# A change to a kernel

A Trainium2 kernel in raw Bass. Each change is traced through the code before it is run; then its result is given, and at the end why.

## The inputs

From the reference program:

~~~python
kernel_name = 'mk_early_fusion_d1_tok_img768_r4_7f7ecd'
~~~

The reference program's inputs, by name, type and shape:

~~~text
x: float32 [16, 3, 224, 224]
txt: float32 [16, 512, 192]
L0_tok_W: float32 [192, 768]
L0_tok_b: float32 [192]
L0_attn_W_in: float32 [192, 902]
L0_attn_conv_w: float32 [512, 4]
L0_attn_conv_b: float32 [512]
L0_attn_dt_bias: float32 [6]
L0_attn_A_log: float32 [6]
L0_attn_D: float32 [6]
L0_attn_norm_w: float32 [384]
L0_attn_W_out: float32 [384, 192]
L0_ffn_Ws: float32 [192, 9]
L0_ffn_bs: float32 [9]
L0_ffn_W1: float32 [9, 192, 768]
L0_ffn_b1: float32 [9, 768]
L0_ffn_W2: float32 [9, 768, 192]
L0_ffn_b2: float32 [9, 192]
~~~

## The kernel

This version passes the check below. Parts that the changes do not touch are left out, as marked.

~~~python
import numpy as np
from contextlib import ExitStack
import concourse.bass as bass
from concourse import mybir
TIMES = 16
N_PATCH = 196
N_TEXT = 512
POSITIONS = N_PATCH + N_TEXT
D = 192
DK0 = 128
DK1 = D - DK0
P = 128
POS_TILE = P // TIMES
GT = 3
GROUPS = -(-POSITIONS // (POS_TILE * GT))
TILES = GROUPS * GT
TOKENS = POSITIONS * TIMES
ROWS = TILES * P
D_INNER = 384
HEADS = 6
HEADDIM = 64
D_STATE = 64
PIX = 768
EXPERTS = 9
D_FF = 768
FCH = D_FF // P
SLOT_TILES = TOKENS // P + EXPERTS
# ... lines 28 to 30 left out
X_SCALE = 2.0 ** 10
PK = 2 * D
E_ROWS = DK1 + 2
class Group:
    def __init__(self, j, r, cycle=2):
        self.j, self.r, self.cycle = j, r, cycle
        self.par = r % 2
    @property
    def n(self):
        return self.j * self.cycle + self.r
    def shift(self, d):
        q = self.r + d
        return Group(self.j + q // self.cycle, q % self.cycle, self.cycle)
# ... lines 44 to 49 left out
class Chain:
    def __init__(self, eng, sem, n, per):
        self.eng, self.sem, self.n, self.per, self.k = eng, sem, n, per, 0
    def step(self, ins):
        self.k += 1
        ins.then_inc(self.sem, 1)
    def sync(self):
        at_least(self.eng, self.sem, self.n * self.per + self.k)
    def link(self, ins):
        self.step(ins)
        self.sync()
    def done(self):
        assert self.k == self.per, (self.k, self.per)
def build_kernel(nc, x, txt, tok_W, tok_b, W_in, conv_w, conv_b, dt_bias, A_log, D_skip, norm_w, W_out,
                 Ws, bs, W1, b1, W2, b2, out):
    f32, bf16, f16, i32 = mybir.dt.float32, mybir.dt.bfloat16, mybir.dt.float16, mybir.dt.int32
    ALU, ACT, AX = mybir.AluOpType, mybir.ActivationFunctionType, mybir.AxisListType
    h_rows = nc.dram_tensor("h_rows", (ROWS, D), f32).ap()
# ... lines 68 to 71 left out
    with ctx:
# ... lines 73 to 83 left out
        ones = sb("ones", [P, P])
# ... lines 85 to 92 left out
        magnitude, magnitude_all, bits, scale, inverse = [sb(n, [P, 4]) for n in
                                                          ("magnitude", "magnitude_all", "bits", "scale", "inverse")]
        inv_h, inv_out, g_scale, neg_inv_out, inv_logit, inv_in, inv_in2 = [
            sb(n, [P, 1]) for n in ("inv_h", "inv_out", "g_scale", "neg_inv_out", "inv_logit", "inv_in", "inv_in2")]
        sizes, sizes2 = sb("sizes", [P, EXPERTS + 1]), sb("sizes2", [P, EXPERTS + 1])
        g_scale_row = sb("g_scale_row", [2, P], f16)
# ... lines 99 to 116 left out
        b1_in, b1_hi, b1_lo = sb("b1_in", [P, B1C]), sb("b1_hi", [P, B1C], f16), sb("b1_lo", [P, B1C], f16)
        B2P = EXPERTS * D // B2R
        b2_in, b2_hi, b2_lo = sb("b2_in", [B2P, B2R]), sb("b2_hi", [B2P, B2R], f16), sb("b2_lo", [B2P, B2R], f16)
        HALF = 8 * 224
        RB = 2 * 3 * 14
        ET = N_PATCH // 2
# ... lines 123 to 137 left out
        arena = sb("arena", [P, ARENA])
        stage = arena[:, 0:STAGE]
        XTW = RB * 14
        XT = [[arena[:, STAGE + (2 * r + u) * XTW:STAGE + (2 * r + u + 1) * XTW] for u in range(2)] for r in range(2)]
        patch_WT = arena[:, STAGE + 4 * XTW:STAGE + 4 * XTW + 6 * D].rearrange("p (c i d) -> p c i d", c=3, i=2)
        class Area:
            def __init__(self, at=0):
                self.at = at
            def take(self, size, parts=P):
                a = arena[0:parts, self.at:self.at + size]
                self.at += size
                assert self.at <= ARENA, self.at
# ... lines 150 to 163 stand in the diff
        rows = [k3(r, ROW_W) for r in rows_flat]
        rows_h = [k3(r.bitcast(f16), 2 * ROW_W) for r in rows_flat]
        n32 = k3(ar.take(GT * D), D)
        nAC = ar.take(GT * P).bitcast(f16).rearrange("p (a k t) -> p a k t", a=2, k=GT)
        nD = ar.take(GT * P // 2).bitcast(f16).rearrange("p (k t) -> p k t", k=GT)
        nE = ar.take(GT * P // 2).bitcast(f16).rearrange("p (k t) -> p k t", k=GT)
        decay_in = ar.take(GT * HEADS * TIMES)
        decay = ar.take(GT * HEADS * TIMES)
        G_m = k3(ar.take(GT * P), P)
        M_all = ar.take(GT * HEADS * P).rearrange("p (k h t) -> p k h t", k=GT, h=HEADS)
# ... lines 174 to 203 left out
        seg0, count, before, total_e, tiles_e, tile_end, slot0 = [rt.take(EXPERTS) for _ in range(7)]
# ... lines 205 to 208 left out
        SL = SLOT_TILES
        sums, = [rt.take(2 * SL)]
        row_f, empty, time_f, past = rt.take(SL), rt.take(SL), rt.take(SL), rt.take(SL * EXPERTS).rearrange("p (i e) -> p i e", e=EXPERTS)
# ... lines 212 to 230 left out
        ps = ctx.enter_context(nc.psum_tensor("ps", [P, 8, 512], f32))
# ... lines 232 to 236 left out
        ld_b = sem("ld_b")
        mx_v = sem("mx_v")
        mx_done = sem("mx_done")
        sc_v = sem("sc_v")
        sc_g = sem("sc_g")
        cv_hi = sem("cv_hi")
        cv_lo = sem("cv_lo")
        bias_v = sem("bias_v")
        ld_pix = sems("ld_pix", 2)
        txt_copied = sem("txt_copied")
        pad_zeroed = sem("pad_zeroed")
# ... lines 248 to 255 left out
        pix_ev_a = sem("pix_ev_a")
        pix_ev_v = sem("pix_ev_v")
        emb_mm = sem("emb_mm")
        emb_v = sem("emb_v")
        st_emb = sems("st_emb", 2)
# ... lines 261 to 324 left out
        two_mm = sem("two_mm")
        mix_c = sem("mix_c")
        mix_done = sem("mix_done")
        block = ctx.enter_context(nc.Block())
# ... lines 329 to 335 stand in the diff
        MX_FIRST, MX_V = 8, 13
        SC_ROUTER, SC_ALL = 18, 29
        DT_LINKS = 9 + LOG1P_TERMS - 1
        RT_COUNT, RT_SLOT = 16, 35
        SM_LINKS = 8
        WP_BANKS = ((0, 5), (5, 5), (10, 4))
        T2_BANK = (2, 3, 4)
        Y_BANK = (7, 6, 7)
        O_BANK, O_COL = (1, 1, 0), (0, D, 0)
        def pix_move(group, u, q, w0, nw_):
            src = ps[:, 1 + 3 * u + q, 0:nw_ * RB].rearrange("p (w r) -> p w r", r=RB)
            dst = XT[group.par][u].rearrange("p (r w) -> p w r", w=14)[:, w0:w0 + nw_]
            return dst, src
        def valid(group, total=GROUPS):
            n = group.n
            return not isinstance(n, int) or 0 <= n < total
        LOOP0, LOOP1 = 6, 28
        SLOT_LOOP0, SLOT_LOOP1 = 4, 92
        def pipeline(eng, step, first=-1, loop0=LOOP0, loop1=LOOP1, last=GROUPS + 3, cycle=2):
            for n in range(first, loop0):
                step(Group(n // cycle, n % cycle, cycle))
            with eng.Fori(loop0 // cycle, loop1 // cycle) as j:
                for r in range(cycle):
# ... lines 359 to 365 stand in the diff
                between()
# ... lines 367 to 375 stand in the diff
            pipeline(eng, step, -2, SLOT_LOOP0, SLOT_LOOP1, SLOT_TILES + 1, 4)
        def slot_valid(group):
            return valid(group, SLOT_TILES)
        def form_M(eng, k):
            g = G_m[:, k, :].rearrange("p (n j) -> p n j", j=TIMES).unsqueeze(1).to_broadcast([P, HEADS, POS_TILE, TIMES])
            d = decay.rearrange("p (k h j) -> p k h j", k=GT, h=HEADS)[:, k].unsqueeze(2).to_broadcast([P, HEADS, POS_TILE, TIMES])
            return eng.tensor_tensor(M_all[:, k].rearrange("p h (n j) -> p h n j", j=TIMES), g, d, ALU.mult)
        @block.sync
        def _(sp):
            sp.dma_start(patch_W, tok_W.rearrange("(a p) k -> p a k", a=2)).then_inc(ld_pw, 16)
            sp.dma_start(pix[0], x_blocks[0:RB, 0:HALF]).then_inc(ld_pix[0], 16)
            sp.dma_start(pix[1], x_blocks[0:RB, HALF:2 * HALF]).then_inc(ld_pix[1], 16)
            def load_pix(group):
                for u in range(2):
# ... lines 390 to 393 left out
                    sp.dma_start(pix[u], x_blocks[bass.ds(row0, RB), u * HALF:(u + 1) * HALF]).then_inc(ld_pix[u], 16)
            def load_stage(e):
                one = lambda ap: ap[bass.ds(e, 1)].rearrange("a p f -> p (a f)") if len(ap.shape) == 3 else ap[bass.ds(e, 1)]
                sp.dma_start(stage[:, 0:D_FF], one(W1[:, 0:DK0, :])).then_inc(ld_stage, 16)
                for i in range(2):
                    sp.dma_start(stage[i * DK1:(i + 1) * DK1, D_FF:2 * D_FF], one(W1[:, DK0:D, :])).then_inc(ld_stage, 16)
# ... lines 400 to 403 left out
            def patch_step(s):
# ... lines 405 to 407 left out
                if valid(prv, 8):
                    for b in range(2):
                        entry = prv.n * 2 + b
                        if not isinstance(entry, int):
                            entry = sp.snap(entry)
                        at_least(sp, emb_v, 2 * prv.n + b + 1)
                        sp.dma_start(emb_rows[:, bass.ds(entry, 1)], hp[b].unsqueeze(1)).then_inc(st_emb[b], 16)
                e = s.shift(1).n
                if not isinstance(e, int):
# ... lines 417 to 427 stand in the diff
                    row0 = sp.snap(row0)
                return dst, row0, s
            def load_h(group):
                dst, row0, s = load_rows(h_in[group.par], group, ld_h)
                at_least(sp, x32_done, group.n - 1)
                sp.dma_start(dst, h_rows[bass.ds(row0, GT * P), :].rearrange("(k p) d -> p k d", p=P)).then_inc(ld_h[group.par], 16)
            def load_res(group):
                dst, row0, s = load_rows(rows[group.par][:, :, D:2 * D], group, ld_res)
                at_least(sp, st_rows[group.par], 16 * group.j)
                sp.dma_start(dst, h_rows[bass.ds(row0, GT * P), :].rearrange("(k p) d -> p k d", p=P)).then_inc(ld_res[group.par], 16)
            def store_rows(group):
# ... lines 439 to 442 left out
                sp.dma_start(ffn_rows[bass.ds(row0, GT * P), :].rearrange("(k p) d -> p k d", p=P), rows[group.par]).then_inc(st_rows[group.par], 16)
            def step(group):
                if valid(group.shift(2)):
                    load_h(group.shift(2))
                if valid(group.shift(-3)):
                    store_rows(group.shift(-3))
                if valid(group.shift(-1)):
                    load_res(group.shift(-1))
                e = split_of(group)
                if e is not None:
                    if e + 1 < EXPERTS:
                        sp.wait_ge(cv_hi, e + 1)
                        sp.wait_ge(cv_lo, e + 1)
                        load_stage(e + 1)
                if e == 1:
                    sp.wait_ge(bias_v, 4)
                    for r, (one, two) in enumerate(((b1_hi, b2_hi), (b1_lo, b2_lo))):
                        sp.dma_start(b1_rows[r].rearrange("(p c) -> p c", c=B1C), one[:, :]).then_inc(st_b, 16)
                        sp.dma_start(b2_rows[r].rearrange("(p c) -> p c", c=B2R), two[:, :]).then_inc(st_b, 16)
# ... lines 462 to 468 stand in the diff
        @block.gpsimd
        def _(pool):
            pool.memset(zeros, 0.0).then_inc(prep_g, 1)
            pool.memset(ident[:, :], 0.0).then_inc(prep_g, 1)
# ... lines 473 to 480 left out
            pool.dma_start(h_rows[TOKENS:ROWS, :].rearrange("(p a) d -> p (a d)", p=96),
                           zeros[0:96, :]).then_inc(pad_zeroed, 16)
            blocks = [[-TIMES, POS_TILE], [0, TIMES]]
            up_blocks = [[TIMES, POS_TILE], [0, TIMES]]
            pool.affine_select(out=later[:, :], in_=later[:, :], compare_op=ALU.is_gt, fill=0.0, base=0,
# ... lines 486 to 488 left out
            pool.wait_ge(prep_g, 9)
            pool.affine_select(out=later[:, :], in_=later[:, :], compare_op=ALU.is_ge, fill=0.0, base=TIMES - 1,
                               pattern=up_blocks, channel_multiplier=-1).then_inc(prep_g, 1)
            pool.affine_select(out=causal[:, :], in_=causal[:, :], compare_op=ALU.is_ge, fill=0.0, base=0,
# ... lines 493 to 506 stand in the diff
                settle(pool, settled_g)
                neg, shift, mean = {id(rs1): (neg1, shift1, mv1), id(rs2): (neg2, shift2, mv2), id(rsy): (None, None, None)}[id(dst)]
                tmp = {id(rs1): var1, id(rs2): var2, id(rsy): ms}[id(dst)]
                ch.link(pool.tensor_scalar(tmp, src, scale / times ** 2, EPS / times ** 2, ALU.mult, ALU.add))
# ... lines 511 to 520 left out
            def step(group):
                nxt, prv, pp = group.shift(1), group.shift(-1), group.shift(-2)
                if valid(prv):
                    at_least(pool, dec_done, prv.n + 1)
                    at_least(pool, Gm_done, prv.n + 1)
                    at_least(pool, y_mm, 3 * prv.n)
                    form_M(pool, 1).then_inc(M_g, 1)
                if valid(nxt):
                    at_least(pool, x32_done, nxt.n)
                if valid(nxt):
                    power(mv1.rearrange("p (k s) -> p s k", s=2)[:, 1, :], rs1, ln1_p, nxt, 1.0, ln1_c, 6 * (nxt.n + 1), X_SCALE)
                if valid(prv):
                    form_M(pool, 2).then_inc(M_g, 1)
                if valid(nxt):
                    at_least(pool, xhi_done, nxt.n + 1)
                    lo_parts(xn_h, xn32).then_inc(xlo_done, 1)
                if valid(pp):
                    at_least(pool, n32_done, pp.n)
                if valid(pp):
                    power(mv2.rearrange("p (k s) -> p s k", s=2)[:, 1, :], rs2, ln2_p, pp, 1.0, ln2_c, 6 * (pp.n + 1), X_SCALE)
                if valid(pp):
                    at_least(pool, nhi_done, pp.n + 1)
                    lo_parts(rows_h[pp.par], n32).then_inc(nlo_done, 1)
                if valid(prv):
                    power(ssq, rsy, rsy_c, prv, 1.0 / D_INNER, sq_done, 3 * (prv.n + 1))
                if valid(group):
                    at_least(pool, silu_done, 4 * group.n + 3)
                    at_least(pool, y1_done, 3 * group.n)
                    for k in range(GT):
                        ins = pool.tensor_tensor(
                            xD[:, k, :].rearrange("p (h e) -> p h e", h=HEADS),
# ... lines 552 to 557 stand in the diff
            pool.iota(iota_q, [[1, P]], base=0, channel_multiplier=0, allow_small_or_imprecise_dtypes=True).then_inc(rt_g, 1)
            pool.iota(iota_i, [[1, SL]], base=0, channel_multiplier=0, allow_small_or_imprecise_dtypes=True).then_inc(rt_g, 1)
            pool.iota(iota_i16, [[1, SL]], base=0, channel_multiplier=0, allow_small_or_imprecise_dtypes=True).then_inc(rt_g, 1)
            pool.iota(row_p1, [[1, 1]], base=1, channel_multiplier=1, allow_small_or_imprecise_dtypes=True).then_inc(rt_g, 1)
            pool.memset(earlier_rows[:, :], 1.0).then_inc(rt_g, 1)
            pool.wait_ge(rt_g, 5)
            pool.affine_select(out=earlier_rows[:, :], in_=earlier_rows[:, :], compare_op=ALU.is_gt, fill=0.0, base=0,
# ... lines 565 to 575 left out
            def scatter(t):
# ... lines 577 to 582 left out
                pool.indirect_dma_start(out_rows, bass.IndirectOffsetOnAxis(ap=ids_out[:, t.r:t.r + 1], axis=0),
                                        mixed[t.par], None,
                                        bounds_check=TOKENS - 1, oob_is_err=False).then_inc(f_out[t.r], 16)
# ... lines 586 to 592 left out
        def _(act):
# ... lines 594 to 608 left out
                act.dma_start(ws_in[i * DK1:(i + 1) * DK1, EXPERTS:2 * EXPERTS], Ws[DK0:D, :]).then_inc(ld_w, 16)
            act.dma_start(bs_in[:, :], bs.rearrange("(a c) -> a c", a=1)).then_inc(ld_w, 16)
            act.dma_start(nw, norm_w.rearrange("(c p) -> p c", p=P), allow_slow_non_contiguous=True).then_inc(ld_w, 16)
            act.dma_start(b1_in[:, :], b1.rearrange("e f -> (e f)").rearrange("(p c) -> p c", c=B1C)).then_inc(ld_b, 16)
            act.dma_start(b2_in[:, :], b2.rearrange("e f -> (e f)").rearrange("(p c) -> p c", c=B2R)).then_inc(ld_b, 16)
# ... lines 614 to 619 stand in the diff
                    act.dma_start(WsE[DK1 + r:DK1 + r + 1, :], bs_h[:, r * EXPERTS:(r + 1) * EXPERTS]).then_inc(ld_w, 16)
            def patch_step(s):
                if valid(s, 8):
# ... lines 623 to 630 stand in the diff
                def tanh(q):
                    if not valid(group):
                        return
                    at_least(act, proj_mm, 4 * group.n + q + 1)
# ... lines 635 to 639 left out
                    if q < 3:
                        act.activation(zs[par][:, q, :], ps[:, b, 0:384], ACT.Tanh, scale=inv_in[:, 0:1])
                        act.activation(xs[par][:, q, :], ps[:, b + 1, 0:384], ACT.Tanh, scale=inv_in[:, 0:1]).then_inc(th_done, 1)
                    else:
                        act.activation(Bs[par], ps[0:D_STATE, b, 0:384], ACT.Tanh, scale=inv_in[0:D_STATE, 0:1])
                        act.activation(Cs[par], ps[0:D_STATE, b + 1, 0:384], ACT.Tanh, scale=inv_in[0:D_STATE, 0:1]).then_inc(th_done, 1)
# ... lines 646 to 653 left out
                def move_y(k):
# ... lines 655 to 659 left out
                    act.activation(yT[:, k, :], ps[:, T2_BANK[k], 0:384], ACT.Copy).then_inc(t2_ev, 1)
                def move_split(AC, DD, E, sem_):
                    act.activation(AC, ps[:, 0, 0:384].bitcast(f16).rearrange("p (a k t) -> p a k t", a=2, k=GT), ACT.Copy).then_inc(sem_, 1)
                    src = ps[:, 1, 0:192].bitcast(f16).rearrange("p (k t) -> p k t", k=GT)
                    act.activation(DD, src, ACT.Copy).then_inc(sem_, 1)
                    act.activation(E[0:DK1], src[0:DK1], ACT.Copy).then_inc(sem_, 1)
# ... lines 666 to 670 left out
                if valid(prv):
# ... lines 672 to 674 left out
                    act.activation(decay, ps[:, 6, 0:GT * HEADS * TIMES], ACT.Exp).then_inc(E_done, 1)
                tanh(1)
                square(0)
                if valid(nxt):
# ... lines 679 to 681 left out
                    for k in range(GT):
                        last = act.activation(xn32[:, k, :], h_in[nxt.par][:, k, :], ACT.Identity, scale=rs1[:, k:k + 1], bias=shift1[:, k:k + 1])
                    last.then_inc(x32_done, 1)
                    at_least(act, x32_done, nxt.n + 1)
                    act.activation(xn_h[:, :, 0:D], xn32, ACT.Copy).then_inc(xhi_done, 1)
                if valid(p3):
                    at_least(act, lg_read, p3.n + 1)
                    act.activation(le_, ld_, ACT.Exp, scale=inv_logit[:, 0:1]).then_inc(sm_exp, 1)
# ... lines 690 to 700 left out
                if valid(pp):
                    at_least(act, ln2_p, 4 * (pp.n + 1))
                    at_least(act, nlo_done, pp.n)
                    for k in range(GT):
                        last = act.activation(n32[:, k, :], rows[pp.par][:, k, D:2 * D], ACT.Identity, scale=rs2[:, k:k + 1], bias=shift2[:, k:k + 1])
                    last.then_inc(n32_done, 1)
                    at_least(act, n32_done, pp.n + 1)
                    act.activation(rows_h[pp.par][:, :, 0:D], n32, ACT.Copy).then_inc(nhi_done, 1)
# ... lines 709 to 712 left out
                if e is not None:
                    act.wait_ge(ld_stage, 64 * (EXPERTS + e + 1))
                    act.wait_ge(sc_v, SC_ALL)
                    act.activation(W1A[:, e, :], stage[:, 0:D_FF], ACT.Identity, scale=scale[:, 2:3])
                    act.activation(W1D[:, e, :], stage[:, D_FF:2 * D_FF], ACT.Identity, scale=scale[:, 2:3])
                    act.activation(W2hi[:, e].rearrange("p c d -> p (c d)"), stage[:, 2 * D_FF:STAGE], ACT.Identity, scale=scale[:, 3:4]).then_inc(cv_hi, 1)
            pipeline(act, step)
            act.wait_ge(rt_g, 4)
            with act.Fori(0, TILES // HOT) as j:
# ... lines 722 to 724 left out
                act.activation(at_i[:, ks, 1, :], at_i[:, ks, 1, :], ACT.Identity, scale=row_p1).then_inc(hot_p, 1)
            act.wait_ge(rt_slots, 1)
            act.activation(sums, ps[:, 0, 0:2 * SL], ACT.Copy).then_inc(rt_a, 1)
            def slot_step(t):
                if slot_valid(t):
                    at_least(act, hid_mm, t.n + 1)
                    for i, bank in enumerate((3, 1)):
                        at_least(act, lo_done[i], t.n)
                        act.activation(g32[i].rearrange("p (b f) -> p b f", b=2), ps[:, bank:bank + 2, 0:384], ACT.Gelu, scale=inv_h[:, 0:1]).then_inc(gelu_done[i], 1)
                        at_least(act, gelu_done[i], t.n + 1)
                        at_least(act, two_mm, t.n - 1)
                        act.activation(g_hi[i][t.par], g32[i], ACT.Identity, scale=g_scale[:, 0:1]).then_inc(hi_done[i], 1)
            slot_pipeline(act, slot_step)
        @block.vector
        def _(dve):
            def cut(group):
                for u in range(2):
                    at_least(dve, ld_pix[u], 16 * (group.n + 1))
                    at_least(dve, pix_T, 2 * group.n + u - 1)
                    dve.tensor_copy(pix_by_patch[u].rearrange("p (w i j) -> p w i j", i=8, j=16),
                                    pix[u].rearrange("p (i w j) -> p w i j", i=8, j=16)).then_inc(pix_cut, 1)
                    if not isinstance(group.n, int) or group.n > 0:
                        move_pixels(group.shift(-1), u)
# ... lines 748 to 756 stand in the diff
            for n, bank in enumerate((0, 7, 4)):
                dve.tensor_copy(patch_WT[:, n], ps[:, bank, 0:2 * D].rearrange("p (i d) -> p i d", i=2)).then_inc(prep_v, 1)
            ch.k = 3
            def set_scales(cols, links):
                c = Chain(dve, sc_v, 0, 0)
                c.k = links
                c.link(dve.tensor_scalar(magnitude_all[:, cols], magnitude_all[:, cols], 2.0 ** -20, 2.0 ** 60, ALU.max, ALU.min))
                c.link(dve.tensor_scalar(bits[:, cols].bitcast(i32), magnitude_all[:, cols].bitcast(i32), 0x7f800000, None, ALU.bitwise_and))
                c.step(dve.tensor_scalar(scale[:, cols].bitcast(i32), bits[:, cols].bitcast(i32), -1.0, float(268 << 23), ALU.mult, ALU.add))
                c.link(dve.tensor_scalar(inverse[:, cols], bits[:, cols], 2.0 ** -14, None, ALU.mult))
                return c
            def between():
# ... lines 769 to 785 left out
                mx = Chain(dve, mx_v, 0, 0)
                def largest(dst, src):
                    return dve.tensor_reduce(dst, src, AX.X, ALU.max, apply_absolute_value=True)
                mx.step(largest(magnitude[:, 0:1], ws_in[:, :]))
                mx.step(largest(sizes[:, 0:1], Wa))
                mx.step(largest(sizes[:, 1:2], Wb))
                mx.step(dve.memset(sizes[:, 2:4], 0.0))
                mx.sync()
                mx.step(largest(sizes[0:1, 2:3], in_bias))
                mx.link(largest(sizes[0:1, 3:4], bs_in[:, :]))
# ... lines 796 to 801 stand in the diff
                sc.step(dve.tensor_scalar(inv_logit[:, :], inverse[:, 0:1], 1.0 / X_SCALE, None, ALU.mult))
                sc.link(dve.tensor_scalar(inv_in[:, :], inverse[:, 1:2], 1.0 / X_SCALE, None, ALU.mult))
                sc.link(dve.tensor_tensor(inv_in2[:, :], inv_in[:, :], inv_in[:, :], ALU.mult))
                sc.step(dve.tensor_scalar(causal_s[:, :], causal[:, :], inv_in2[:, :], None, ALU.mult))
                for src_a, src_b, bias, bias_hl, by, (A, B, DD, E) in (
# ... lines 807 to 813 left out
                    dve.scalar_tensor_tensor(bias_hl[1], bias, by[0:1], bias_hl[0], ALU.mult, ALU.subtract).then_inc(bias_v, 1)
                assert sc.k == SC_ROUTER, sc.k
            def patch_step(s):
# ... lines 817 to 822 left out
                if valid(prv, 8):
                    if not valid(prv.shift(-1)):
                        dve.wait_ge(ld_tb, 16)
                    for b in range(2):
                        at_least(dve, emb_mm, 2 * prv.n + b + 1)
                        at_least(dve, st_emb[b], 16 * prv.n)
                        dve.tensor_tensor(hp[b], ps[0:ET, 7 * b, 0:2 * D].rearrange("p (f d) -> p f d", f=2),
                                          tok_b_bc[0:ET, :].unsqueeze(1).to_broadcast([ET, 2, D]), ALU.add).then_inc(emb_v, 1)
# ... lines 831 to 863 stand in the diff
                e3 = lambda t: t.rearrange("p (k e) -> p k e", k=GT)
                bc = lambda t: t.unsqueeze(2).to_broadcast([P, GT, EXPERTS])
                cd = Chain(dve, dt_c, group.n, DT_LINKS)
                def silu(q):
# ... lines 868 to 871 left out
                    if q < 3:
# ... lines 873 to 877 left out
                        dve.scalar_tensor_tensor(xs[par][:, q, :], xs[par][:, q, :], 1.0, ps[:, b + 1, 0:384], ALU.add, ALU.mult).then_inc(silu_done, 1)
                    else:
                        dve.scalar_tensor_tensor(Bs[par], Bs[par], 1.0, ps[0:D_STATE, b, 0:384], ALU.add, ALU.mult)
                        dve.scalar_tensor_tensor(Cs[par], Cs[par], 1.0, ps[0:D_STATE, b + 1, 0:384], ALU.add, ALU.mult).then_inc(silu_done, 1)
                def y_tile(k):
# ... lines 883 to 889 left out
                    dve.tensor_tensor(y[:, k, :], ps[:, Y_BANK[k], 0:384], xD[:, k, :], ALU.add).then_inc(y1_done, 1)
                    at_least(dve, y1_done, 3 * prv.n + k + 1)
                    dve.scalar_tensor_tensor(y[:, k, :], y[:, k, :], inv_in2[:, 0:1], zs[prv.par][:, k, :], ALU.mult, ALU.mult).then_inc(y2_done, 1)
# ... lines 893 to 902 left out
                if valid(prv):
                    at_least(dve, E_done, prv.n + 1)
                    dve.tensor_tensor(decay.rearrange("p (s j) -> p s j", j=TIMES), decay.rearrange("p (s j) -> p s j", j=TIMES),
                                      dts.unsqueeze(2).to_broadcast([P, SH, TIMES]), ALU.mult).then_inc(dec_done, 1)
# ... lines 907 to 924 left out
                if valid(pp):
                    at_least(dve, rsy_c, 2 * (pp.n + 1))
                    at_least(dve, ld_res[pp.par], 16 * (pp.j + 1))
                    for k in range(GT):
                        at_least(dve, o_mm, 3 * pp.n + max(k + 1, 2))
                        dve.scalar_tensor_tensor(rows[pp.par][:, k, D:2 * D], ps[:, O_BANK[k], O_COL[k]:O_COL[k] + D], rsy[:, k:k + 1],
                                                 rows[pp.par][:, k, D:2 * D], ALU.mult, ALU.add).then_inc(h2_done, 1)
                if valid(p3):
                    cs.sync()
                    dve.tensor_tensor(e3(ld_), lg, bc(lmax), ALU.subtract).then_inc(lg_read, 1)
# ... lines 935 to 990 left out
                if sm_on:
                    cs.sync()
                    cs.done()
                    dve.scalar_tensor_tensor(rows[p3.par][:, :, 2 * D:ROW_W].rearrange("p k a -> p (k a)"), r_now, 0.5, pmax,
                                             ALU.is_gt, ALU.mult).then_inc(row_done, 1)
                if dt_on:
# ... lines 997 to 1007 left out
                    dve.tensor_tensor(decay_in.rearrange("p (s j) -> p s j", j=TIMES),
                                      a_.unsqueeze(2).to_broadcast([P, SH, TIMES]),
                                      causal16[:, :].unsqueeze(1).to_broadcast([P, SH, TIMES]), ALU.mult).then_inc(dec_in_done, 1)
                if valid(group):
                    at_least(dve, G_mm, group.n + 1)
                    at_least(dve, M_v, group.n)
# ... lines 1014 to 1019 stand in the diff
                    s1, s2 = scale[:, 2:3], scale[:, 3:4]
                    dve.scalar_tensor_tensor(W1B[:, e, :], stage[:, 0:D_FF], s1, W1A[:, e, :], ALU.mult, ALU.subtract)
                    dve.scalar_tensor_tensor(W1E[0:DK1, e, :], stage[0:DK1, D_FF:2 * D_FF], s1[0:DK1], W1D[0:DK1, e, :], ALU.mult, ALU.subtract)
                    dve.scalar_tensor_tensor(W2lo[:, e].rearrange("p c d -> p (c d)"), stage[:, 2 * D_FF:STAGE], s2,
                                             W2hi[:, e].rearrange("p c d -> p (c d)"), ALU.mult, ALU.subtract).then_inc(cv_lo, 1)
# ... lines 1025 to 1065 left out
            with dve.Fori(0, TILES // HOT) as j:
                k0 = dve.snap(j * HOT)
                ks = bass.ds(k0, HOT)
                dve.tensor_tensor(at_i[:, ks, 1, :], iota_i16.unsqueeze(1).to_broadcast([P, HOT, SL]),
                                  slot_i[:, ks].unsqueeze(2).to_broadcast([P, HOT, SL]), ALU.is_equal).then_inc(hot_i, 1)
# ... lines 1071 to 1073 left out
                dve.tensor_tensor(at_i[:, ks, 0, :], at_i[:, ks, 1, :], iota_i16[:, ks].unsqueeze(2).to_broadcast([P, HOT, SL]), ALU.mult).then_inc(hot_k, 1)
# ... lines 1075 to 1080 left out
            rc.link(dve.tensor_scalar(empty, sums[:, SL:2 * SL], 0.5, float(ROWS), ALU.is_lt, ALU.mult))
            rc.link(dve.scalar_tensor_tensor(row_f, sums[:, 0:SL], float(P), sums[:, SL:2 * SL], ALU.mult, ALU.add))
            rc.link(dve.scalar_tensor_tensor(row_f, row_f, -1.0, empty, ALU.add, ALU.add))
            rc.link(dve.tensor_copy(row_ids, row_f))
            rc.link(dve.tensor_scalar(row_tmp, row_ids, TIMES - 1, None, ALU.bitwise_and))
# ... lines 1086 to 1091 stand in the diff
            for b in range(2):
                last = dve.memset(fE[b][DK1:E_ROWS, :], X_SCALE)
            last.then_inc(rt_done, 1)
            def slot_step(t):
                nxt, prv = t.shift(1), t.shift(-1)
# ... lines 1097 to 1102 left out
                if slot_valid(prv):
# ... lines 1104 to 1115 left out
                    dve.scalar_tensor_tensor(mixed[prv.par], o[:, D:2 * D], wo, mixed[prv.par], ALU.mult, ALU.add).then_inc(mix_done, 1)
                if slot_valid(t):
                    for i in range(2):
                        at_least(dve, hi_done[i], t.n + 1)
                        at_least(dve, two_mm, t.n - 1)
                        dve.scalar_tensor_tensor(g_lo[i][t.par], g32[i], g_scale[:, 0:1], g_hi[i][t.par], ALU.mult, ALU.subtract).then_inc(lo_done[i], 1)
            slot_pipeline(dve, slot_step)
        @block.tensor
        def _(pe):
# ... lines 1125 to 1127 left out
            for c, bank in enumerate((0, 7, 4)):
                for i in range(2):
                    for a in range(2):
                        last = nc.tensor.transpose(ps[:, bank, i * D + a * 96:i * D + (a + 1) * 96], pw[:, a, i, :, c], ident[0:96, 0:96])
            last.then_inc(prep_pe, 1)
            def patch_step(s):
                prv = s.shift(-1)
                if valid(s, 8):
                    for u in range(2):
# ... lines 1137 to 1141 left out
                        for q, (w0, nw_) in enumerate(WP_BANKS):
                            for w in range(nw_):
                                last = nc.tensor.transpose(ps[:, 1 + 3 * u + q, w * RB:(w + 1) * RB], pix_by_patch[u][:, (w0 + w) * P:(w0 + w + 1) * P], ident[0:RB, 0:RB])
                        last.then_inc(pix_T, 1)
                if valid(prv, 8):
                    at_least(pe, pix_ev_a, 2 * (prv.n + 1))
                    at_least(pe, pix_ev_v, 2 * (prv.n + 1))
                    for b in range(2):
                        at_least(pe, emb_v, 2 * (prv.n - 1) + b + 1)
                        for f in range(2):
                            for m in range(6):
                                c, u = m // 2, m % 2
                                col = (b * 3 + c) * N_PATCH + f * ET
                                last = nc.tensor.matmul(ps[0:ET, 7 * b, f * D:(f + 1) * D], XT[prv.par][u][:, col:col + ET], patch_WT[:, c, u, :],
                                                        start=(m == 0), stop=(m == 5))
                        last.then_inc(emb_mm, 1)
# ... lines 1158 to 1161 left out
            def step(group):
                nxt, prv, pp, p3 = group.shift(1), group.shift(-1), group.shift(-2), group.shift(-3)
                par = group.par
                def split_T(src, sem_):
                    AC, DD = ps[:, 0, :].bitcast(f16), ps[:, 1, :].bitcast(f16)
                    for k in range(GT):
                        nc.tensor.transpose(AC[:, k * P:(k + 1) * P], src[:, k, 0:DK0], ident_h[:, :])
                        nc.tensor.transpose(AC[:, (GT + k) * P:(GT + k + 1) * P], src[:, k, D + DK1:PK], ident_h[:, :])
                        last = nc.tensor.transpose(DD[:, k * P:(k + 1) * P], src[:, k, DK0:D + DK1], ident_h[:, :])
                    last.then_inc(sem_, 1)
                def proj(group, q):
# ... lines 1173 to 1181 left out
                    for m, (T, W, n) in enumerate(((xAC[:, 0], WiA, P), (xAC[:, 0], WiB, P), (xAC[:, 1], WiA, P), (xDD, WiD, P), (xE, WiE, E_ROWS))):
                        if q < 3:
                            for i, (c0, c1) in enumerate(((0, 384), (384, PROJ))):
                                last = nc.tensor.matmul(ps[:, b + i, 0:c1 - c0], T[0:n, q], W[0:n, c0:c1], start=m == 0, stop=m == 4)
                        else:
                            for i in range(2):
                                c0 = PROJ + i * D_STATE
                                last = nc.tensor.matmul(ps[0:D_STATE, b + i, 0:384], W[0:n, c0:c0 + D_STATE], T[0:n].rearrange("p k t -> p (k t)"),
                                                        start=m == 0, stop=m == 4)
                    last.then_inc(proj_mm, 1)
                def y_tile(k):
# ... lines 1193 to 1204 left out
                    for h in range(HEADS):
                        last = nc.tensor.matmul(ps[:, Y_BANK[k], h * HEADDIM:(h + 1) * HEADDIM], M_all[:, k, h, :],
# ... lines 1207 to 1216 left out
                if valid(p3):
                    at_least(pe, t3_ev, 3 * (p3.n + 1))
                    for k in range(GT):
                        o = ps[:, 0, 384 + k * EXPERTS:384 + (k + 1) * EXPERTS]
                        for m, (T, W) in enumerate(((nAC[:, 0, k], WsA[:, :]), (nAC[:, 0, k], WsB[:, :]), (nAC[:, 1, k], WsA[:, :]),
                                                    (nD[:, k], WsD[:, :]), (nE[0:E_ROWS, k], WsE[0:E_ROWS, :]))):
                            last = nc.tensor.matmul(o, T, W, start=m == 0, stop=m == 4)
                    last.then_inc(lg_mm, 1)
                if valid(pp):
                    for k in range(GT):
                        at_least(pe, t2_ev, 3 * pp.n + k + 1)
                        for c in range(3):
                            last = nc.tensor.matmul(ps[:, O_BANK[k], O_COL[k]:O_COL[k] + D], yT[:, k, c * P:(c + 1) * P], Wo[:, c, :],
# ... lines 1230 to 1246 left out
                if valid(prv):
                    at_least(pe, t2_ev, 3 * prv.n)
                    for k in range(GT):
# ... lines 1250 to 1253 left out
                        for c in range(3):
                            last = nc.tensor.transpose(ps[:, T2_BANK[k], c * P:(c + 1) * P], y[:, k, c * P:(c + 1) * P], ident[:, :])
# ... lines 1256 to 1258 left out
                if valid(group):
                    at_least(pe, silu_done, 4 * (group.n + 1))
                    for k in range(GT):
                        last = nc.tensor.matmul(ps[:, 7, k * P:(k + 1) * P], Bs[par][:, k * P:(k + 1) * P], Cs[par][:, k * P:(k + 1) * P],
# ... lines 1263 to 1297 left out
            def slot_step(t):
                nxt, prv = t.shift(1), t.shift(-1)
                if slot_valid(t):
                    e = load_expert(t)
                    at_least(pe, fx_ev, t.n + 1)
                    T = fT[t.par]
                    at_least(pe, gelu_done[0], t.n)
                    at_least(pe, gelu_done[1], t.n)
                    for c in range(FCH):
                        for m, (W, n, r) in enumerate(((W1A, P, T[:, 0:P]), (W1A, P, T[:, P:2 * P]), (W1B, P, T[:, 0:P]),
                                                       (W1D, P, T[:, 2 * P:3 * P]), (W1E, E_ROWS, fE[t.par][0:E_ROWS, :]))):
                            for i, bank in ((1, 1), (0, 3)):
                                o = ps[:, bank + c // 3, (c % 3) * P:(c % 3 + 1) * P]
                                lhs = W[0:n, 0, c * P:(c + 1) * P] if i else W[0:n, bass.ds(e, 1), c * P:(c + 1) * P]
                                last = nc.tensor.matmul(o, lhs, r, start=m == 0, stop=m == 4)
# ... lines 1313 to 1315 left out
                if slot_valid(nxt):
# ... lines 1317 to 1319 left out
                    for i, col in enumerate((0, D + DK1, DK0)):
                        last = nc.tensor.transpose(fx[:, i * P:(i + 1) * P], tok_h[nxt.r][:, col:col + P], ident_h[:, :])
                    last.then_inc(fx_mm, 1)
                if slot_valid(prv):
                    at_least(pe, mix_done, prv.n - 1)
                    for i in (1, 0):
# ... lines 1326 to 1328 left out
                        for c in range(FCH):
                            hi, lo = g_hi[i][prv.par][:, c * P:(c + 1) * P], g_lo[i][prv.par][:, c * P:(c + 1) * P]
# ... lines 1331 to 1334 left out
                        last = nc.tensor.matmul(o, g_scale_row[:, :], b2h[:, 0, :] if i else b2h[:, bass.ds(ep, 1), :], start=False, stop=True)
# ... lines 1336 to 1358 left out
~~~

## The check

Each version is built for the chip and then run in the instruction-level simulator with its race detector on. The run must end, and the outputs must be finite and agree with the reference within bounds. A version can fail by a data race, a semaphore race, a deadlock, NaN or inf, wrong values, a read of memory that it has not written, or a refusal by the build. The simulator fills memory that was never written with NaN and refuses most reads of bytes that still belong to an earlier tile. The race detector takes semaphore waits and drains, with what follows from them, as order. Queue order serves between TensorE's matmuls and transposes, except in the row-tile case below; on another engine it does not order a compute instruction's write after an earlier compute instruction's read, whatever the distance. It also counts as data races, when nothing orders them, two engines on one PSUM bank and 32-partition quadrant, reads included; two matmuls from different row tiles of one tiling mode into one bank and quadrant; and two Pool instructions in which different Q7 cores both read or both write the same 16 partitions, the cores being counted from each operand's start partition. A wait on an engine's compute instruction covers its earlier compute instructions. Most reads of SBUF or PSUM bytes last written under another tensor's name are refused, padding included.

## Change 1, to the kernel above

~~~diff
--- before.py
+++ after.py
@@ -150,14 +150,14 @@
                 return a
         ar = Area(STAGE)
         k3 = lambda ap, w: ap.rearrange("p (k w) -> p k w", w=w)
+        zs = [k3(ar.take(GT * D_INNER), D_INNER) for _ in range(2)]
+        xs = [k3(ar.take(GT * D_INNER), D_INNER) for _ in range(2)]
         h_in = [k3(ar.take(GT * D), D) for _ in range(2)]
         xn32 = k3(ar.take(GT * D), D)
         xn_h = k3(ar.take(GT * D).bitcast(f16), PK)
         xAC = ar.take(GT * P).bitcast(f16).rearrange("p (a k t) -> p a k t", a=2, k=GT)
         xDD = ar.take(GT * P // 2).bitcast(f16).rearrange("p (k t) -> p k t", k=GT)
         xE = ar.take(GT * P // 2).bitcast(f16).rearrange("p (k t) -> p k t", k=GT)
-        zs = [k3(ar.take(GT * D_INNER), D_INNER) for _ in range(2)]
-        xs = [k3(ar.take(GT * D_INNER), D_INNER) for _ in range(2)]
         Bs = [ar.take(GT * P, D_STATE) for _ in range(2)]
         Cs = [ar.take(GT * P, D_STATE) for _ in range(2)]
         rows_flat = [ar.take(GT * ROW_W) for _ in range(2)]
@@ -329,7 +329,7 @@
         def pair(q):
             return 2 + 2 * (q % 2)
         x_blocks = x.rearrange("b c (h i) w -> (b c h) (i w)", i=16)
-        emb_rows = h_rows[0:N_PATCH * TIMES, :].rearrange("(f p b) d -> p b f d", f=2, b=TIMES)
+        emb_rows = h_rows[N_TEXT * TIMES:TOKENS, :].rearrange("(f p b) d -> p b f d", f=2, b=TIMES)
         out_rows = out.rearrange("b n d -> (b n) d")
         N_SMALL_LOADS = 21
         PREP_V = 17
@@ -359,7 +359,7 @@
                     step(Group(j, r, cycle))
             for n in range(loop1, last):
                 step(Group(n // cycle, n % cycle, cycle))
-        def patch_pipeline(eng, step, between=None):
+        def patch_pipeline(eng, step, between=None, later_on=None):
             step(Group(0, 0))
             step(Group(0, 1))
             if between:
@@ -367,9 +367,12 @@
             with eng.Fori(1, 3) as j:
                 step(Group(j, 0))
                 step(Group(j, 1))
-            for n in range(6, 9):
-                step(Group(n // 2, n % 2))
-        SPLIT_AT = [-1, 0, 1, 2, 3, 4, 5, LOOP1, LOOP1 + 1]
+            step(Group(3, 0))
+            if later_on:
+                later_on()
+            step(Group(3, 1))
+            step(Group(4, 0))
+        SPLIT_AT = [0, 1, 2, 3, 4, 5, LOOP1, LOOP1 + 1, LOOP1 + 2]
         def split_of(group):
             return SPLIT_AT.index(group.n) if isinstance(group.n, int) and group.n in SPLIT_AT else None
         def slot_pipeline(eng, step):
@@ -417,11 +420,6 @@
                     e = sp.snap(e)
                 at_least(sp, mx_done, s.n + 1)
                 load_stage(e if not isinstance(e, int) or e < EXPERTS else 0)
-            patch_pipeline(sp, patch_step)
-            sp.wait_ge(pad_zeroed, 16)
-            sp.wait_ge(st_emb[0], 16 * 8)
-            sp.wait_ge(st_emb[1], 16 * 8)
-            sp.wait_ge(txt_copied, 16)
             def load_rows(dst, group, s):
                 row0 = group.n * (GT * P)
                 if not isinstance(row0, int):
@@ -462,7 +460,13 @@
                     sp.wait_ge(st_b, 64)
                     sp.dma_start(W1E[DK1:E_ROWS, :, :].rearrange("a e f -> a (e f)"), b1_rows).then_inc(ld_experts, 16)
                     sp.dma_start(b2h[:, :, :].rearrange("a e f -> a (e f)"), b2_rows).then_inc(ld_experts, 16)
-            load_h(Group(0, 0))
+            def first_rows():
+                sp.wait_ge(txt_copied, 16)
+                load_h(Group(0, 0))
+            patch_pipeline(sp, patch_step, None, first_rows)
+            sp.wait_ge(pad_zeroed, 16)
+            sp.wait_ge(st_emb[0], 16 * 8)
+            sp.wait_ge(st_emb[1], 16 * 8)
             pipeline(sp, step)
             for r in range(4):
                 sp.wait_ge(f_out[r], 16 * ((SLOT_TILES - r + 3) // 4))
@@ -493,14 +497,12 @@
                                pattern=blocks, channel_multiplier=1).then_inc(prep_g, 1)
             pool.iota(iota9p9[:, :], [[1, EXPERTS]], base=9, channel_multiplier=0,
                       allow_small_or_imprecise_dtypes=True).then_inc(prep_g, 1)
-            pool.wait_ge(ld_pix[1], 16)
-            pool.dma_start(h_rows[N_PATCH * TIMES:TOKENS, :].rearrange("(n b) d -> n b d", b=TIMES),
+            pool.wait_ge(ld_pix[1], 16 * 3)
+            pool.dma_start(h_rows[0:N_TEXT * TIMES, :].rearrange("(n b) d -> n b d", b=TIMES),
                            txt.rearrange("b n d -> n b d")).then_inc(txt_copied, 16)
             RMAX = bass.bass_isa.ReduceOp.max
             pool.wait_ge(mx_v, MX_FIRST)
             pool.partition_all_reduce(magnitude_all[:, 0:2], magnitude[:, 0:2], P, RMAX).then_inc(sc_g, 1)
-            pool.wait_ge(mx_v, MX_V)
-            pool.partition_all_reduce(magnitude_all[:, 2:4], magnitude[:, 2:4], P, RMAX).then_inc(sc_g, 1)
             def power(src, dst, sem_, group, scale, ready, count, times=1.0):
                 ch = Chain(pool, sem_, group.n, 2 if dst is rsy else 4)
                 at_least(pool, ready, count)
@@ -552,6 +554,9 @@
                             xs[group.par][:, k, :].rearrange("p (h e) -> p h e", h=HEADS),
                             D_bc[:, :].unsqueeze(2).to_broadcast([P, HEADS, HEADDIM]), ALU.mult)
                     ins.then_inc(xD_done, 1)
+                if isinstance(group.n, int) and group.n == -1:
+                    pool.wait_ge(mx_v, MX_V)
+                    pool.partition_all_reduce(magnitude_all[:, 2:4], magnitude[:, 2:4], P, RMAX).then_inc(sc_g, 1)
             pipeline(pool, step)
             pool.wait_ge(st_rows[0], 16 * (GROUPS // 2))
             pool.wait_ge(st_rows[1], 16 * (GROUPS // 2))
@@ -614,6 +619,7 @@
             def between():
                 act.wait_ge(ld_w, 16 * N_SMALL_LOADS)
                 act.activation(neg_A[:, :], small_in[:, 0:6], ACT.Exp).then_inc(prep_a, 1)
+            def later_on():
                 act.wait_ge(bias_v, 2)
                 for r in range(2):
                     act.dma_start(WiE[DK1 + r:DK1 + r + 1, :], in_bias_h[:, r, :]).then_inc(ld_w, 16)
@@ -623,8 +629,10 @@
                     for u in range(2):
                         act.wait_ge(pix_T, s.n * 2 + u + 1)
                         at_least(act, emb_mm, 2 * (s.n - 1))
-                        act.activation(*pix_move(s, u, 0, *WP_BANKS[0]), ACT.Copy).then_inc(pix_ev_a, 1)
-            patch_pipeline(act, patch_step, between)
+                        for q in (0, 1):
+                            last = act.activation(*pix_move(s, u, q, *WP_BANKS[q]), ACT.Copy)
+                        last.then_inc(pix_ev_a, 1)
+            patch_pipeline(act, patch_step, between, later_on)
             def step(group):
                 nxt, prv, pp, p3 = group.shift(1), group.shift(-1), group.shift(-2), group.shift(-3)
                 par = group.par
@@ -748,9 +756,7 @@
             def move_pixels(group, u):
                 at_least(dve, pix_T, group.n * 2 + u + 1)
                 at_least(dve, emb_mm, 2 * (group.n - 1))
-                for q in (1, 2):
-                    last = dve.tensor_copy(*pix_move(group, u, q, *WP_BANKS[q]))
-                last.then_inc(pix_ev_v, 1)
+                dve.tensor_copy(*pix_move(group, u, 2, *WP_BANKS[2])).then_inc(pix_ev_v, 1)
             ch = Chain(dve, prep_v, 0, 0)
             cut(Group(0, 0))
             dve.wait_ge(prep_pe, 1)
@@ -796,6 +802,8 @@
                 mx.step(dve.tensor_reduce(magnitude[:, 1:2], sizes[:, 0:3], AX.X, ALU.max))
                 mx.step(dve.tensor_tensor(magnitude[:, 0:1], magnitude[:, 0:1], sizes[:, 3:4], ALU.max))
                 assert mx.k == MX_FIRST, mx.k
+                mx.sync()
+            def split_small():
                 dve.wait_ge(sc_g, 1)
                 sc = set_scales(slice(0, 2), 0)
                 s0, s1 = scale[:, 0:1], scale[:, 1:2]
@@ -831,33 +839,34 @@
                 at_least(dve, ld_stage, 64 * (s.n + 1))
                 dve.tensor_reduce(sizes[:, bass.ds(s.n, 1)], stage[:, 0:2 * D_FF], AX.X, ALU.max, apply_absolute_value=True)
                 dve.tensor_reduce(sizes2[:, bass.ds(s.n, 1)], stage[:, 2 * D_FF:STAGE], AX.X, ALU.max, apply_absolute_value=True).then_inc(mx_done, 1)
-            patch_pipeline(dve, patch_step, between)
-            dve.wait_ge(ld_b, 32)
-            dve.wait_ge(mx_done, EXPERTS)
-            mx = Chain(dve, mx_v, 0, 0)
-            mx.k = MX_FIRST
-            dve.wait_ge(sc_v, SC_ROUTER)
-            mx.step(dve.memset(sizes2[:, EXPERTS:EXPERTS + 1], 0.0))
-            mx.link(dve.tensor_reduce(sizes[:, EXPERTS:EXPERTS + 1], b1_in[:, :], AX.X, ALU.max, apply_absolute_value=True))
-            mx.link(dve.tensor_reduce(sizes2[0:B2P, EXPERTS:EXPERTS + 1], b2_in[:, :], AX.X, ALU.max, apply_absolute_value=True))
-            mx.step(dve.tensor_reduce(magnitude[:, 2:3], sizes[:, :], AX.X, ALU.max))
-            mx.step(dve.tensor_reduce(magnitude[:, 3:4], sizes2[:, :], AX.X, ALU.max))
-            assert mx.k == MX_V, mx.k
-            dve.wait_ge(sc_g, 2)
-            sc = set_scales(slice(2, 4), SC_ROUTER)
-            sc.step(dve.tensor_scalar(inv_h[:, :], inverse[:, 2:3], 1.0 / X_SCALE, None, ALU.mult))
-            sc.link(dve.tensor_scalar(g_scale[:, :], scale[:, 2:3], 2.0 ** -7, 2.0 ** 15, ALU.mult, ALU.min))
-            sc.link(dve.tensor_scalar(g_scale[:, :], g_scale[:, :], 2.0 ** -14, None, ALU.max))
-            sc.step(dve.tensor_scalar(g_scale_row[:, :], ones[0:2, :], g_scale[0:2, :], None, ALU.mult))
-            sc.link(dve.reciprocal(inv_out[:, :], g_scale[:, :]))
-            sc.link(dve.tensor_scalar(inv_out[:, :], inv_out[:, :], inverse[:, 3:4], None, ALU.mult))
-            sc.step(dve.tensor_scalar(neg_inv_out[:, :], inv_out[:, :], -1.0, None, ALU.mult))
-            assert sc.k == SC_ALL, sc.k
-            for src, hi, lo, by, n in ((b1_in, b1_hi, b1_lo, scale[:, 2:3], P), (b2_in, b2_hi, b2_lo, scale[:, 3:4], B2P)):
-                sc.link(dve.tensor_scalar(hi[:, :], src[:, :], by[0:n], None, ALU.mult))
-                dve.scalar_tensor_tensor(lo[:, :], src[:, :], by[0:n], hi[:, :], ALU.mult, ALU.subtract).then_inc(bias_v, 1)
+            patch_pipeline(dve, patch_step, between, split_small)
             dve.memset(xE[DK1:E_ROWS], X_SCALE)
             dve.memset(nE[DK1:E_ROWS], X_SCALE).then_inc(prep_v, 1)
+            def expert_scales():
+                dve.wait_ge(ld_b, 32)
+                dve.wait_ge(mx_done, EXPERTS)
+                mx = Chain(dve, mx_v, 0, 0)
+                mx.k = MX_FIRST
+                dve.wait_ge(sc_v, SC_ROUTER)
+                mx.step(dve.memset(sizes2[:, EXPERTS:EXPERTS + 1], 0.0))
+                mx.link(dve.tensor_reduce(sizes[:, EXPERTS:EXPERTS + 1], b1_in[:, :], AX.X, ALU.max, apply_absolute_value=True))
+                mx.link(dve.tensor_reduce(sizes2[0:B2P, EXPERTS:EXPERTS + 1], b2_in[:, :], AX.X, ALU.max, apply_absolute_value=True))
+                mx.step(dve.tensor_reduce(magnitude[:, 2:3], sizes[:, :], AX.X, ALU.max))
+                mx.step(dve.tensor_reduce(magnitude[:, 3:4], sizes2[:, :], AX.X, ALU.max))
+                assert mx.k == MX_V, mx.k
+                dve.wait_ge(sc_g, 2)
+                sc = set_scales(slice(2, 4), SC_ROUTER)
+                sc.step(dve.tensor_scalar(inv_h[:, :], inverse[:, 2:3], 1.0 / X_SCALE, None, ALU.mult))
+                sc.link(dve.tensor_scalar(g_scale[:, :], scale[:, 2:3], 2.0 ** -7, 2.0 ** 15, ALU.mult, ALU.min))
+                sc.link(dve.tensor_scalar(g_scale[:, :], g_scale[:, :], 2.0 ** -14, None, ALU.max))
+                sc.step(dve.tensor_scalar(g_scale_row[:, :], ones[0:2, :], g_scale[0:2, :], None, ALU.mult))
+                sc.link(dve.reciprocal(inv_out[:, :], g_scale[:, :]))
+                sc.link(dve.tensor_scalar(inv_out[:, :], inv_out[:, :], inverse[:, 3:4], None, ALU.mult))
+                sc.step(dve.tensor_scalar(neg_inv_out[:, :], inv_out[:, :], -1.0, None, ALU.mult))
+                assert sc.k == SC_ALL, sc.k
+                for src, hi, lo, by, n in ((b1_in, b1_hi, b1_lo, scale[:, 2:3], P), (b2_in, b2_hi, b2_lo, scale[:, 3:4], B2P)):
+                    sc.link(dve.tensor_scalar(hi[:, :], src[:, :], by[0:n], None, ALU.mult))
+                    dve.scalar_tensor_tensor(lo[:, :], src[:, :], by[0:n], hi[:, :], ALU.mult, ALU.subtract).then_inc(bias_v, 1)
             def step(group):
                 nxt, prv, pp, p3 = group.shift(1), group.shift(-1), group.shift(-2), group.shift(-3)
                 par = group.par
@@ -1014,6 +1023,8 @@
                     at_least(dve, M_g, 2 * group.n)
                     dve.tensor_tensor(G_m, ps[:, 7, 0:384].rearrange("p (k t) -> p k t", k=GT),
                                       causal_s[:, :].unsqueeze(1).to_broadcast([P, GT, P]), ALU.mult).then_inc(Gm_done, 1)
+                if isinstance(group.n, int) and group.n == -1:
+                    expert_scales()
                 e = split_of(group)
                 if e is not None:
                     dve.wait_ge(cv_hi, e + 1)
@@ -1086,6 +1097,10 @@
             rc.link(dve.tensor_copy(time_f, row_tmp))
             rc.link(dve.tensor_scalar(row_tmp, row_ids, 4, None, ALU.logical_shift_right))
             rc.link(dve.tensor_copy(row_f, row_tmp))
+            rc.step(dve.tensor_scalar(empty, row_f, N_TEXT - 0.5, -float(POSITIONS), ALU.is_gt, ALU.mult))
+            rc.link(dve.tensor_scalar(sums[:, 0:SL], row_f, POSITIONS - 0.5, float(POSITIONS), ALU.is_gt, ALU.mult))
+            rc.link(dve.scalar_tensor_tensor(empty, empty, float(N_PATCH), sums[:, 0:SL], ALU.add, ALU.add))
+            rc.link(dve.tensor_tensor(row_f, row_f, empty, ALU.add))
             rc.link(dve.scalar_tensor_tensor(row_f, time_f, float(POSITIONS), row_f, ALU.mult, ALU.add))
             dve.tensor_copy(out_ids, row_f).then_inc(rt_done, 1)
             dve.wait_ge(rt_done, 1)
~~~

### Trace

1. The diff in order.
- Arena: `zs` and `xs` are taken first after `Area(STAGE)`, so `h_in`, `xn32`, `xn_h`, `xAC`, `xDD`, `xE` move up.
- `emb_rows` becomes h_rows rows 8192 to 11327.
- `patch_pipeline` gains `later_on` between steps 6 and 7. `SPLIT_AT` moves one group later.
- SP: the four waits before the main pipeline are split. `first_rows` (wait `txt_copied`, then `load_h(Group(0, 0))`) becomes SP's `later_on`.
- Pool: the text copy goes to rows 0 to 8191 and waits for `ld_pix[1]` at 48. The second all-reduce moves into step -1.
- ACT: the `bias_v` part becomes `later_on`, and ACT moves pixel chunks q 0 and 1.
- DVE: moves only q 2. `between` is cut at `mx.sync()`, and the rest is `split_small`. `expert_scales` runs at step -1.
- DVE routing: four links remap the position.

2. Pixel moves. ACT now does q 0 and 1 and increments `pix_ev_a` on the last of the two. DVE does q 2 and increments `pix_ev_v`. Each still counts once per u, and PE waits for `2 * (prv.n + 1)` on both. The wait on `pix_T` precedes each move, and `emb_mm` at `2 * (s.n - 1)` guards the reuse of XT. The chunks write disjoint w ranges (0 to 4, 5 to 9, 10 to 13) from separate banks `1 + 3u + q`. This closes.

3. Row order. Text now holds positions 0 to 511, patches 512 to 707. For position p below 512: `empty` = 0, `sums` = 0, plus 196, giving p + 196. For p from 512 to 707: -708 + 196 = -512, giving 0 to 195. For p above 707: -708 + 708 + 196 = 196, still beyond 707. `rc.step` on `empty` and `rc.link` on `sums` write different buffers, and the link waits for both before the third reads them. `sums` is no longer needed: `row_f` consumed it earlier in linked operations. Tokens of one position are 16 consecutive rows, and the causal blocks are of 16, so position order does not affect the scan. Correct.

4. Could the moved all-reduce deadlock? DVE runs `expert_scales` at the end of step -1: `mx_v` reaches 13, then it waits for `sc_g` at 2. Pool reaches the all-reduce at the end of its step -1, after `power` for group 0, which needs `ln1_c` at 6, and `xhi_done` at 1. ACT supplies `xhi_done` after `ln1_p`; it reads the expert scales only where `e is not None`, now from group 0. The DVE lines that raise `ln1_c` are left out; the printed placement of `expert_scales` is near the end of the step. No cycle is visible.

5. `SPLIT_AT`'s nine entries are 0 to 5 and 28, 29, 30. GROUPS is 30 (708 / 24 rounded up), so the pipeline's tail runs n = 28 to 32 and each index is met as a Python int. SP's wait for `bias_v` at 4 at e = 1 now falls at group 1, after DVE's step -1. Fine.

6. Could ACT's `later_on` and DVE's `split_small` block each other? ACT waits for `bias_v` at 2, which `split_small` raises after `sc_g` at 1. Pool needs `mx_v` at 8, from `between`, and the text copy's issue needs only `ld_pix[1]` at 48, the third pixel load. None needs step 7. It closes on the printed lines.

7. Now the early `load_h(Group(0, 0))`. Sizes in arena columns: RB = 84, so XTW = 84 * 14 = 1176. From STAGE, XT[0][0] is 0 to 1175, XT[0][1] 1176 to 2351, XT[1][0] 2352 to 3527, XT[1][1] 3528 to 4703. `patch_WT` starts at `STAGE + 4 * XTW` and is 6 * 192 = 1152 long: 4704 to 5855.

8. The new order of takes, from the same STAGE: `zs` 2 * 1152 = 2304, `xs` another 2304, total 4608. `h_in[0]` is GT * D = 576 columns: 4608 to 5183. `h_in[1]` is 5184 to 5759, and `xn32` 5760 to 6335. So `h_in[0]` covers the last 96 columns of XT[1][1] and the first 480 columns of `patch_WT`, on all 128 partitions.

9. Is the load ordered after the last reads of those bytes? SP issues it after its patch step 6. There `prv.n` is 5, and the strongest printed wait on the embeddings is `at_least(sp, emb_v, 2 * prv.n + b + 1)`, that is 12: embeddings 0 to 5. `mx_done` at 7 comes from DVE's step 6, which handles embedding 5. Then come `txt_copied` at 16, Pool's copy gated by the third pixel load, and `at_least(sp, x32_done, -1)`, which asks nothing. `load_rows` has no wait. The `emb_v` and `st_emb` waits that cover embeddings 6 and 7 follow later.

10. Who still reads? PE's embedding matmuls for groups 6 and 7 take `patch_WT[:, c, u, :]` for all c and u. Column offset `(2c + u) * 192` puts (0,0), (0,1) and half of (1,0) inside the 480 overwritten columns. Group 7 has par 1, so its XT[1][1] slices, which reach column 1175 for b = 1, c = 2, f = 1, also meet the overlap, and ACT or DVE writes that XT for group 7 as well. Group 7's pixels on ACT are even issued after ACT's own `later_on`.

11. Does some other chain order PE's group 7 before the DMA? The omitted SP lines of the patch step stand before its printed waits; at step 6 a wait there for group 7's matmuls would have to precede SP's stores of embedding 5, and none is shown. Pool's text copy gives no path to PE's last groups. In the previous version the load stood after `st_emb` reached 128 on both, so all embeddings were finished; that cover is what the move takes away. Only the `h_in[1]` load still has it.

12. Other early writers: `xn32` overlaps `patch_WT` at 5760 to 5855, but ACT writes it after `ln1_p`, and DVE's part of that chain runs after its step 8, which waited for `emb_mm` at 16. `xE` starts past 6912, clear of `patch_WT`. `zs` and `xs` lie on XT but are written only after projections that follow the patches. These close.

13. Weighing. The DMA into `h_in[0]` against PE's reads of `patch_WT` in embeddings 6 and 7 is unordered on every schedule. Corrupted weights would also give wrong patch rows, but the race detector meets the pair first; the bytes are all under the name `arena`, so no read under a foreign name arises. The forecast is a data race in SBUF.

Verdict before the run: it fails with a data race (chance of passing: 6 in 100).

### Result

The version failed with a data race.

~~~text
RaceCondition: Single-core race (core 0)
WRITE(arena) without proper synchronization with prior op READ(arena) which is PE instruction #399, but this WRITE is only synchronized with PE instructions through #352. The current op is SDMA packets on HWDGE queue of SP (qSPDynamicHW) engines 0,1,2,3,4,5,6,7,8,9,10,11,12,13,14,15 (#61 on engine 0).
Prior Instruction I-5015 :  PE Matmult out=[dt.float32@ps_set+3776:[[4096, 98], [1, 192]]] in=[dt.float32@arena_set+7392:[[23948, 128], [1, 192]], dt.float32@arena_set+3374:[[23948, 128], [1, 98]]] start_tensor_calc=True stop_tensor_calc=False tile_size=(128, 128) tile_position=(0, 0) 
Current Instruction I-226 :  SP DMACopy wait:S[txt_copied]>=16 out=[dt.float32@arena_set+7296:[[23948, 128], [192, 3], [1, 192]]] in=[dt.float32@h_rows_set:[[192, 128], [24576, 3], [1, 192]]] queue=qSPDynamicHW mode=Copy oob_is_err=True cce_op=AluOpType.bypass single_packet=False ant_dge_precooked=True  update:S[ld_h0]+=16
~~~

## Trying a fix

Steps 7 to 11 found it. The write from arena column 7296 is `h_in[0]`; the read at 7392 is `patch_WT`, in PE #399, ordered only through #352. `h_in[0]` must start past `patch_WT`, at 8544 or later. A wait there for embedding 7 would stall SP's own steps 7 and 8.

~~~diff
--- before.py
+++ after.py
@@ -153,8 +153,8 @@
         zs = [k3(ar.take(GT * D_INNER), D_INNER) for _ in range(2)]
         xs = [k3(ar.take(GT * D_INNER), D_INNER) for _ in range(2)]
-        h_in = [k3(ar.take(GT * D), D) for _ in range(2)]
         xn32 = k3(ar.take(GT * D), D)
         xn_h = k3(ar.take(GT * D).bitcast(f16), PK)
         xAC = ar.take(GT * P).bitcast(f16).rearrange("p (a k t) -> p a k t", a=2, k=GT)
+        h_in = [k3(ar.take(GT * D), D) for _ in range(2)]
         xDD = ar.take(GT * P // 2).bitcast(f16).rearrange("p (k t) -> p k t", k=GT)
         xE = ar.take(GT * P // 2).bitcast(f16).rearrange("p (k t) -> p k t", k=GT)
~~~

`h_in[0]` moves to 8832 to 9407, past the end of `patch_WT` at 8543. `xn32`, `xn_h` and `xAC` take the overlap; their first writes follow `ln1_p`, hence DVE's wait for all sixteen `emb_mm`. `xDD` and everything after it keep their places, so the total is unchanged. The remaining risk is a left-out buffer aliased at 8832, or a second fault in the moved scale work; neither shows in the printed lines. Chance of passing: 83 in 100.

The patched version passed the check.

The pass confirms that moving `h_in` past `patch_WT` cures the fault (not run on a chip). It gives up neither the early load nor columns. "must start past" is too strong: a buffer outside `arena` would also do. `ln1_p`'s link to DVE's wait is a guess at left-out lines. On printed lines the rejected wait would deadlock if it were put on `emb_v` or `st_emb`: DVE's add for embedding 7 needs `st_emb` at 112, and SP issues the stores that complete that count in its step 7. A wait for `emb_mm` at 16 would not meet that cycle, since DVE's add for embedding 6 needs `st_emb` only at 96.

## Why change 1 failed

A DMA may overwrite bytes that an engine reads or writes only when what its queue has waited for covers the engine's last read and write of them; the check counts only waits, drains and what follows from them as order. `txt_copied` covers the DRAM rows that `load_h(Group(0, 0))` reads, not the arena columns it writes.

Before the change `h_in[0]` started at STAGE, on XT[0][0] and clear of `patch_WT`, and the load followed `st_emb` at 128 on both, which orders it after all embeddings.

On a chip the result could be wrong (not run): the Trainium skill's architecture page says engines synchronize only through semaphores, and none orders this DMA after those reads, so weights could be overwritten before use.

The trace in hindsight. The forecast was right, and steps 8 to 10 decided it.

Step 11: "Only the `h_in[1]` load still has it" is false; every `load_h` issued by `pipeline(sp, step)`, later `h_in[0]` loads included, follows the `st_emb` waits. Step 4, of ACT: "it reads the expert scales only where `e is not None`" is false too; `slot_step` reads `inv_h` and `g_scale`, which `expert_scales` forms. Step 1: "`SPLIT_AT` moves one group later" holds for eight of its nine entries; e = 6 moves from group 5 to group 28.

Step 11 leaned on left-out SP lines, and steps 4 and 12 on left-out `ln1_c` lines. The failing result settles the first. The patched version's run settles the deadlock doubts of steps 4 and 6, since it keeps those lines.

To carry over. When a load is issued earlier and its buffer is re-placed in a shared arena, add up the columns it now covers and check that the waits left before it cover the engines' last reads and writes of each of them.
